# A change to a kernel

A Trainium2 kernel in raw Bass. Each change is traced through the code before it is run; then its result is given, and at the end why.

## The inputs

The reference program's inputs, by name, type and shape:

~~~text
L0_attn_a_x: float32 [4, 1024, 128]
L0_attn_a_Wqkv: float32 [384, 128]
L0_attn_a_bqkv: float32 [384]
L0_attn_a_Wo: float32 [128, 128]
L0_attn_a_bo: float32 [128]
L0_attn_b_W_in: float32 [2, 512, 128]
L0_attn_b_conv_w: float32 [2, 256, 4]
L0_attn_b_conv_b: float32 [2, 256]
L0_attn_b_W_x: float32 [2, 40, 256]
L0_attn_b_W_dt: float32 [2, 256, 8]
L0_attn_b_b_dt: float32 [2, 256]
L0_attn_b_A_log: float32 [2, 256, 16]
L0_attn_b_D: float32 [2, 256]
L0_attn_b_W_out: float32 [2, 128, 256]
L0_ffn_gate_weight: float32 [8, 128]
L0_ffn_shared_gate_up: float32 [1876, 128]
L0_ffn_shared_down: float32 [128, 938]
L0_ffn_experts_gate_up: float32 [8, 1876, 128]
L0_ffn_experts_down: float32 [8, 128, 938]
~~~

## The kernel

This version passes the check below. Parts that the changes do not touch are left out, as marked.

~~~python
from contextlib import ExitStack
import concourse.bass as bass
from concourse import mybir
import numpy as np
F32 = mybir.dt.float32
BF16 = mybir.dt.bfloat16
I32 = mybir.dt.int32
U32 = mybir.dt.uint32
ALU = mybir.AluOpType
ACT = mybir.ActivationFunctionType
AX = mybir.AxisListType
ds = bass.ds
P = 128
B, T, D = 4, 1024, 128
# ... lines 15 to 31 left out
CA = 4
LODGERS = 8
SLOTS = 2 * NT + E - 1
# ... lines 35 to 42 left out
NL, DI, NS, TAPS, RANK = 2, 256, 16, 4, 8
HALF = DI // P
STREAMS = 2
XR = 2 * NS + RANK
SEG = 512
def wait(eng, sem, value):
    if isinstance(value, int) and value <= 0:
        return
    eng.wait_ge(sem, value)
def hybrid_block_kernel(nc, a, out):
    ctx = ExitStack()
    with ctx:
# ... lines 55 to 58 left out
        X = sb("X", [P, NT * D])
        ident = sb("ident", [P, P])
# ... lines 61 to 68 left out
        before = sb("before", [P, P])
# ... lines 70 to 120 left out
        def inverses(dve, s_std, s_rstd, nth=1, of=whole):
# ... lines 122 to 124 left out
        def deviations(act, s_var, s_std, nth=1, of=whole):
# ... lines 126 to 129 left out
        def attention():
            scope = ExitStack()
            with scope:
                def tb(name, shape, dt=F32):
                    return sb(name, shape, dt, scope)
                def ts(name):
                    spent.append(sem("at_" + name, scope))
                    return spent[-1]
# ... lines 138 to 196 left out
                with nc.Block() as block:
# ... lines 198 to 279 left out
                    def _(dve):
# ... lines 281 to 289 left out
                        def body(n, r):
# ... lines 291 to 295 left out
                            if alive(n, r + 1):
# ... lines 297 to 300 left out
                                dve.tensor_tensor(sc[:].rearrange("p (g h) k -> p g h k", g=NG), score_ps[:, :, 0:HG * KW].rearrange("p g (h k) -> p g h k", h=HG),
                                                  mask[:, int(first), :].unsqueeze(1).unsqueeze(1).to_broadcast([P, NG, HG, KW]), ALU.add).then_inc(s_mask, 1)
# ... lines 303 to 348 left out
                    def _(pe):
# ... lines 350 to 366 left out
                        def body(n, r):
# ... lines 368 to 381 left out
                            if alive(n, r + 2):
# ... lines 383 to 386 left out
                                pe.transpose(qkv_ps[:, 0:P], xn[:, r % 2, :], ident[:]).then_inc(s_x_turned, 1)
# ... lines 388 to 431 left out
        def ffn(n):
            scope = ExitStack()
            with scope:
                def tb(name, shape, dt=F32):
                    return sb(f"f{n}_" + name, shape, dt, scope)
                def ts(name):
                    made = sem(f"f{n}_" + name, scope)
                    if n == 0:
                        spent_ffn.append(made)
                    return made
# ... lines 442 to 457 left out
                with inner:
# ... lines 459 to 527 left out
                    def run(fori, body, before=lambda m: None):
                        def turn(m):
# ... lines 530 to 538 left out
                    with nc.Block() as block:
                        @block.vector
                        def _(dve):
                            count = [0]
                            def own(ins):
                                count[0] += 1
                                ins.then_inc(s_r, 1)
# ... lines 546 to 550 left out
                            def normalise_rows(g):
                                for t in range(g * GROUP, (g + 1) * GROUP):
                                    ins = layernorm(dve, rows[:, t, :], t)
                                ins.then_inc(s_ln, 1)
# ... lines 555 to 584 left out
                            def count_tiles():
                                dve.wait_ge(s_count, 1)
                                own(dve.tensor_copy(sums[:], count_ps[:, 1]))
                                for e in range(E):
                                    ins = dve.tensor_tensor_scan(upto[:, :, e], ones_tile[:], sums[:, :, e], 0.0, ALU.mult, ALU.add)
# ... lines 590 to 621 left out
                            def mark(b):
# ... lines 623 to 627 left out
                                for k in range(2):
                                    ins = dve.tensor_tensor(marked[b % 2][:, :, k * SLOTS:(k + 1) * SLOTS], in_tile[b % 2], spread_out(marks[:, k, :], SLOTS), ALU.mult)
                                ins.then_inc(s_hot, 1)
# ... lines 631 to 691 left out
                            def combine(first, stop):
                                final = []
                                for j, g, w in SHARES[first:stop]:
# ... lines 695 to 697 left out
                                    ins = dve.scalar_tensor_tensor(X[:, j * D:(j + 1) * D], g[:, j, :], w[:, j:j + 1], X[:, j * D:(j + 1) * D],
                                                                   ALU.mult, ALU.add)
                                ins.then_inc(s_sum, 1)
# ... lines 701 to 713 left out
                        def _(act):
                            deviations(act, s_var, s_std)
                            def copy_columns(g):
                                act.wait_ge(s_turn, g + 1)
                                act.activation(cols[:, g * SEG:(g + 1) * SEG], (ta_ps, tb_ps)[g % 2][:], ACT.Copy).then_inc(s_cols, 1)
# ... lines 719 to 725 left out
                            def chunk(g, c, follows):
# ... lines 727 to 729 left out
                                act.activation(gates[chunk_rows(c), c % 2, :], up_ps[0:P if c < NC - 1 else ITAIL, 2 * (c % 2), :], ACT.Silu).then_inc(s_gS, 1)
                                if follows and c == 0:
                                    copy_out(g - 1)
                            def copy_out(g):
                                act.wait_ge(s_dS, g * NC + NC)
                                wait(act, s_tS, g)
                                act.activation(out_cols[:], y_ps[:], ACT.Copy).then_inc(s_yS, 1)
                            shared(chunk, copy_out, EARLY_GROUPS, beside)
                            act.wait_ge(s_route, 1)
                            act.activation(late_cols[:], cols[:, LATE_GROUPS[0] * SEG:GROUPS * SEG], ACT.Copy).then_inc(s_late, 1)
                            def next_columns(t, s):
                                act.wait_ge(s_tx, t + 1)
                                act.activation(xT[:, s, :], xt_ps[:, 0:P], ACT.Copy).then_inc(s_xT2, 1)
                            def body(t, s, i):
                                if exists(t):
                                    wait(act, s_hA, t)
                                    act.wait_ge(s_upA, t + 1)
                                    act.activation(gated[:, A], GATE_A, ACT.Silu).then_inc(s_gA, 1)
# ... lines 748 to 751 left out
                                    act.activation(gated[:, B_], GATE_B[:, 0:WB], ACT.Silu).then_inc(s_gB, 1)
                                    act.activation(gated[HIGH, Z], GATE_Z, ACT.Silu).then_inc(s_gZ, 1)
# ... lines 754 to 757 left out
                        def _(pe):
                            pe.wait_ge(experts_in, EXPERTS_IN)
                            def turn(g):
# ... lines 761 to 825 left out
                            def up(t, s, chunks):
                                for c in chunks:
                                    bank, col = (0, c * P) if c < CA else (2, (c - CA) * P)
# ... lines 829 to 841 left out
                            def turn_in(t, s):
                                pe.wait_ge(s_xin[s], (t - s) * 8 + 16)
                                pe.transpose(xt_ps[:, 0:P], xin[:, s, :], ident[:]).then_inc(s_tx, 1)
# ... lines 845 to 875 left out
                        def _(sp):
                            if n == 0:
                                for used in spent:
                                    sp.sem_clear(used)
# ... lines 880 to 882 left out
                            for c in range(QUARTERS):
                                j = slice(c * NT // QUARTERS, (c + 1) * NT // QUARTERS)
                                sp.wait_ge(s_ln, (c + 1) * GROUPS // QUARTERS)
                                sp.dma_start(tokens_out[n].rearrange("(t p) d -> p t d", p=P)[:, j, :], rows[:, j, :]).then_inc(s_written, 16)
                            for q in range(2):
                                sp.wait_ge(s_home[q], (SLOTS + 1 - q) // 2 * 16)
# ... lines 889 to 893 left out
                            if n == 1:
                                for c in range(QUARTERS):
                                    j = slice(c * NT // QUARTERS, (c + 1) * NT // QUARTERS)
                                    sp.wait_ge(s_sum, -(-2 * j.stop // COMBINED))
                                    if c == QUARTERS - 1:
                                        sp.wait_ge(s_xS, GROUPS)
                                    sp.dma_start(out.rearrange("(t p) d -> p t d", p=P)[:, j, :], X[:].rearrange("p (t d) -> p t d", d=D)[:, j, :]).then_inc(s_out, 16)
                                sp.wait_ge(s_out, 16 * QUARTERS)
                        @block.gpsimd
                        def _(pool):
# ... lines 904 to 934 left out
                            def turn(m):
# ... lines 936 to 950 left out
        def mamba():
            scope = ExitStack()
            with scope:
                def tb(name, shape, dt=F32):
                    return sb("m_" + name, shape, dt, scope)
                def ts(name):
                    return sem("m_" + name, scope)
                C = T // SEG
# ... lines 959 to 967 stand in the diff
                conv_w = tb("conv_w", [P, NL, TAPS, DI])
                gateT_w = tb("gateT_w", [P, NL * DI])
                conv_b = tb("conv_b", [P, NL * HALF])
                x_w = tb("x_w", [P, NL * HALF, XR])
                dt_w = tb("dt_w", [2 * NS + DT_ROWS, NL * DI])
                skip = tb("skip", [P, NL * HALF])
# ... lines 974 to 976 left out
                zu = tb("zu", [P, 2, 2 * HALF, SEG])
                parts = tb("parts", [3 * 32, 2, SEG], BF16)
                delta = tb("delta", [P, 2, HALF, SEG])
                delta_u = tb("delta_u", [P, 2, HALF, SEG])
# ... lines 981 to 984 left out
                def lodge(columns, rows=P):
                    room[0] += columns
                    return spare[0:rows, room[0] - columns:room[0]]
                xT = lodge(STREAMS * WIDE).rearrange("p (s t) -> p s t", s=STREAMS)
                hT = lodge(STREAMS * WIDE).rearrange("p (s t) -> p s t", s=STREAMS)
                c_rep = lodge(C_RING * C_GROUP * SEG).rearrange("p (r n t) -> p r n t", r=C_RING, n=C_GROUP)
                b_rep = lodge(len(AWAY) * SEG).rearrange("p (n t) -> p n t", n=len(AWAY))
                shift = lodge(NT)
                bc = lodge(SEG, 2 * NS + DT_ROWS)
                dA = lodge(DECAYS * HALF * SEG).rearrange("p (r h t) -> p r h t", r=DECAYS, h=HALF)
                in_wT = dA[:, 0].rearrange("p h t -> p (h t)")[:, 0:NL * DI]
                turned = lodge(HALF * SEG)
                xn = lodge(SEG)
# ... lines 998 to 1003 stand in the diff
                y = turned.rearrange("p (h t) -> p h t", h=HALF)
                ps = scope.enter_context(nc.psum_tensor("m_ps", [P, 8, SEG], F32))
                Y = ps[:, 0:HALF, :]
                PB = ps[:, HALF:HALF + B_RING * HALF, :].rearrange("p (r h) t -> p r h t", h=HALF)
                SIDES = ps[:, 6:8, :]
                SIDE0, SIDE1 = ps[:, 6, :], ps[:, 7, :]
                s_w_first, s_w, s_set, s_zero, s_conv_w = ts("w_first"), ts("w"), ts("set"), ts("zeroed"), ts("conv_w")
                s_stats, s_var, s_std, s_rstd = ts("stats"), ts("var"), ts("std"), ts("rstd")
                s_exp_A, s_neg_A = ts("exp_A"), ts("neg_A")
                s_ln, s_added = ts("ln"), ts("added")
                s_side0, s_side1, s_read0, s_read1 = ts("side0"), ts("side1"), ts("read0"), ts("read1")
                s_silu, s_rows, s_bc, s_rounded, s_less, s_parts = (ts(x) for x in ("silu", "rows", "bc", "rounded", "less", "parts"))
                s_soft, s_dt, s_dtu = ts("soft"), ts("dt"), ts("dtu")
                s_rows_out, s_b_rep, s_away, s_last, s_steps, s_shift = (ts(x) for x in ("rows_out", "b_rep", "away", "last", "steps", "shift"))
# ... lines 1018 to 1023 stand in the diff
                           (out_w[:].rearrange("p a d -> p (a d)"), "m_outT"), (spread[:], "m_spread"), (minus[:], "m_minus")]
                FIRST_WEIGHTS, WEIGHTS = 16 * (len(first_weights) + 1), 16 * len(weights)
                LEAD = 3
                lower = [(0, s, t) for t in range(B // STREAMS * C) for s in range(STREAMS)]
                upper = [(1, s, t) for l, s, t in lower]
                UNITS = lower[:LEAD] + [x for pair in zip(upper, lower[LEAD:]) for x in pair] + upper[len(lower) - LEAD:]
                N_UNITS = len(UNITS)
                STEPS = N_UNITS * NS
                TURNS = len(lower)
                def tokens(s, t):
                    return (t // C * STREAMS + s) * TPB + t % C * TILES
                def columns_in(U, k):
# ... lines 1036 to 1046 stand in the diff
                        uses0.append(("conv", V))
                        uses1.append(("conv", V))
# ... lines 1049 to 1064 stand in the diff
                nth_kept = {x: k for k, x in enumerate(kept)}
                with nc.Block() as block:
                    @block.sync
                    def _(sp):
                        sp.dma_start(conv_w[:].rearrange("p l k d -> p (l k d)"), a["m_taps"].to_broadcast([P, NL * TAPS * DI])).then_inc(s_w_first, 16)
                        for dst, name in first_weights:
                            sp.dma_start(dst, a[name]).then_inc(s_w_first, 16)
                        for dst, name in weights:
                            sp.dma_start(dst, a[name]).then_inc(s_w, 16)
                        for used in spent_ffn:
                            sp.sem_clear(used)
                        for V in range(N_UNITS):
                            sp.wait_ge(s_bc, V + 1)
                            if V >= 2:
                                for Q in range((V - 2) * GROUPS, (V - 1) * GROUPS):
                                    sp.wait_ge(s_c[Q % C_RING], 16 * (Q // C_RING + 1))
                                sp.wait_ge(s_b_rep, 16 * (V - 1))
# ... lines 1082 to 1088 stand in the diff
                                wait(sp, s_seen, (Q - C_RING + 1) * C_GROUP)
                                sp.dma_start(c_rep[:, Q % C_RING], rows_out[V % 2][at:at + C_GROUP, :].unsqueeze(0).to_broadcast([P, C_GROUP, SEG])).then_inc(s_c[Q % C_RING], 16)
                    @block.tensor
                    def _(pe):
                        def turn(k):
                            bank, s_side, s_read, nth = (SIDE0, s_side0, s_read0, nth0) if k < 2 else (SIDE1, s_side1, s_read1, nth1)
                            pe.wait_ge(s_ln, k + 1)
                            wait(pe, s_read, nth["turn", k])
                            for i in range(TILES):
                                mm = pe.transpose(bank[:, i * P:(i + 1) * P], xn[:, i * P:(i + 1) * P], ident[:])
                            mm.then_inc(s_side, 1)
                        def convolve(V, h, taps):
                            bank, s_side, s_read, nth = (SIDE0, s_side0, s_read0, nth0) if h == 0 else (SIDE1, s_side1, s_read1, nth1)
                            l = UNITS[V][0]
                            if taps[0] == 0:
                                wait(pe, s_read, nth["conv", V])
                                _, s, t = UNITS[V]
                                if l:
                                    pe.wait_ge(s_read0, nth0["out", UNITS.index((l - 1, s, t))] + 1)
                                elif V:
                                    k = lower.index(UNITS[V])
                                    if k == 1:
                                        pe.wait_ge(s_read0, nth0["turn", k] + 1)
                                    else:
                                        pe.wait_ge(s_read1, nth1["turn", k] + 1)
                            for k in taps:
                                mm = pe.matmul(bank, conv_w[:, l, k, h * P:(h + 1) * P], columns_in(V, k), start=(k == 0), stop=(k == TAPS - 1))
                            if taps[-1] == TAPS - 1:
# ... lines 1117 to 1123 stand in the diff
                            for h in range(HALF):
                                mm = pe.matmul(SIDE1[0:XR], x_w[:, l * HALF + h, :], u(V)[:, h, :], start=(h == 0), stop=(h == HALF - 1))
                            mm.then_inc(s_rows, 1)
                        def subtract(V, k):
                            pe.wait_ge(s_rounded, V * 2 + k + 1)
                            pe.matmul(SIDE1[0:32], minus[32 * k:32 * k + 32, :], parts[32 * k:32 * k + 32, V % 2, :], start=False, stop=True, skip_group_check=True).then_inc(s_less, 1)
                        def steps_of(V, h):
                            l = UNITS[V][0]
                            pe.wait_ge(s_bc, V + 1)
                            pe.wait_ge(s_read0, nth0[f"dt{h}", V])
                            pe.matmul(SIDE0, dt_w[2 * NS:2 * NS + DT_ROWS, l * DI + h * P:l * DI + (h + 1) * P], bc[2 * NS:2 * NS + DT_ROWS, :], start=True, stop=True).then_inc(s_side0, 1)
                        def gate(V, h):
                            bank, s_side, s_read, nth = (SIDE0, s_side0, s_read0, nth0) if h == 0 else (SIDE1, s_side1, s_read1, nth1)
                            l = UNITS[V][0]
                            pe.wait_ge(s_read, nth["gate", V])
                            if h:
                                pe.wait_ge(s_parts, V + 1)
                            pe.matmul(bank, gateT_w[:, l * DI + h * P:l * DI + (h + 1) * P], columns_in(V, HIST), start=True, stop=True).then_inc(s_side, 1)
                        def rows_b(G):
                            U, n = divmod(G, NS)
                            if n == 0:
                                pe.wait_ge(s_parts, U + 1)
                            if G == 1:
                                pe.wait_ge(s_dt, 1)
                            wait(pe, s_state, (G - B_RING + 1) * HALF)
# ... lines 1149 to 1154 stand in the diff
                            if n == 0:
                                wait(pe, s_turned, U)
                            for i in range(TILES):
                                for h in range(HALF):
                                    at = i % 2 * DI + h * P
                                    mm = pe.matmul(Y[:, i // 2, at:at + P], seen[:, n % SEEN, h, i * P:(i + 1) * P], ident[:], is_transpose=True,
# ... lines 1161 to 1168 left out
                        def turn_back(W):
                            pe.wait_ge(s_turned, W + 1)
                            if W + 2 < N_UNITS:
                                pe.wait_ge(s_read0, nth0["conv", W + 2] + 1)
                                pe.wait_ge(s_read1, nth1["conv", W + 2] + 1)
                            else:
                                pe.wait_ge(s_read0, nth0["out", W])
                                pe.wait_ge(s_read1, len(uses1))
# ... lines 1177 to 1181 left out
                        def project_out(W):
                            l = UNITS[W][0]
                            pe.wait_ge(s_y, W + 1)
# ... lines 1185 to 1191 left out
                            mm.then_inc(s_side0, 1)
                        turn(0)
                        pe.wait_ge(s_read0, nth0["turn", 0] + 1)
# ... lines 1195 to 1198 left out
                        turn(1)
                        pe.wait_ge(s_w, WEIGHTS)
                        rows_of(0)
                        pe.wait_ge(s_bc, 1)
                        for h in range(HALF):
                            mm = pe.matmul(PB[:, 1, h, :], dt_w[2 * NS:2 * NS + DT_ROWS, h * P:(h + 1) * P], bc[2 * NS:2 * NS + DT_ROWS, :], start=True, stop=True)
                        mm.then_inc(s_steps, 1)
                        subtract(0, 0)
                        subtract(0, 1)
# ... lines 1208 to 1213 stand in the diff
                            U, n = divmod(G, NS)
# ... lines 1215 to 1220 stand in the diff
                                if n in CONV1:
                                    convolve(V, 1, (2 * n - 4, 2 * n - 3))
                            if W >= 0:
                                if n == BACK:
                                    turn_back(W)
                                if n == OUT:
                                    project_out(W)
                            if V < N_UNITS:
                                if n == ROWS:
                                    rows_of(V)
                                if n in DT:
                                    steps_of(V, n - DT[0])
# ... lines 1233 to 1240 stand in the diff
                                if m >= 0 or U:
                                    accumulate(U * NS + m)
                        accumulate(STEPS - 2)
                        accumulate(STEPS - 1)
                        turn_back(N_UNITS - 1)
                        project_out(N_UNITS - 1)
                    @block.scalar
                    def _(act):
                        deviations(act, s_var, s_std)
                        def columns(k):
                            l, s, t = lower[k]
                            at = PAD + t % C * SEG
# ... lines 1253 to 1274 stand in the diff
                            act.activation(parts[32:64, V % 2, :], SIDE1[0:32], ACT.Copy).then_inc(s_rounded, 1)
                        def round_low(V):
                            act.wait_ge(s_less, V * 2 + 2)
                            act.activation(parts[64:96, V % 2, :], SIDE1[0:32], ACT.Copy).then_inc(s_parts, 1)
                        def steps_in(V, h):
                            act.wait_ge(s_side0, nth0[f"dt{h}", V] + 1)
                            act.activation(delta[:, V % 2, h, :], SIDE0, ACT.Relu)
                            act.activation(delta_u[:, V % 2, h, :], SIDE0, ACT.Abs).then_inc(s_read0, 1)
                        def soft(V):
                            act.wait_ge(s_read0, nth0["dt1", V] + 1)
                            act.activation(delta_u[:, V % 2], delta_u[:, V % 2], ACT.Exp, scale=-1.0).then_inc(s_soft, 1)
                            act.wait_ge(s_soft, V * 2 + 1)
                            act.activation(delta_u[:, V % 2], delta_u[:, V % 2], ACT.Ln, bias=1.0).then_inc(s_soft, 1)
                        def gated(V, h):
                            bank, s_side, s_read, nth = (SIDE0, s_side0, s_read0, nth0) if h == 0 else (SIDE1, s_side1, s_read1, nth1)
                            act.wait_ge(s_side, nth["gate", V] + 1)
                            act.activation(z(V)[:, h, :], bank, ACT.Copy).then_inc(s_read, 1)
                        def decays(G):
                            U, n = divmod(G, NS)
                            l = UNITS[U][0]
                            if n == 0:
                                act.wait_ge(s_dt, U + 1)
                            wait(act, s_state, (G - (B_RING if n in AWAY else DECAYS) + 1) * HALF)
# ... lines 1298 to 1303 stand in the diff
                                act.wait_ge(s_side0, nth0["out", U - 1] + 1)
                            act.activation(turned, Y.rearrange("p k t -> p (k t)"), ACT.Copy).then_inc(s_turned, 1)
                        def projected(W):
                            l, s, t = UNITS[W]
                            if l < NL - 1:
                                at = PAD + t % C * SEG
                                act.wait_ge(s_side0, nth0["out", W] + 1)
                                act.activation(hT[:, s, at:at + SEG], SIDE0, ACT.Copy).then_inc(s_read0, 1)
                        def normalise(k):
# ... lines 1313 to 1315 left out
                            for i in range(TILES):
                                j = tokens(s, t) + i
                                ins = act.activation(xn[:, i * P:(i + 1) * P], X[:, j * D:(j + 1) * D], ACT.Identity, scale=rstd[:, j:j + 1], bias=shift[:, j:j + 1])
                            ins.then_inc(s_ln, 1)
                        def keep(U, n):
                            l, s, t = UNITS[U]
                            act.wait_ge(s_state, (U * NS + n + 2) * HALF)
                            act.activation(last[:, l, s, :, n:n + 2].rearrange("p h n -> p n h"), state[:, n % RING:n % RING + 2, :, SEG - 1], ACT.Copy).then_inc(s_last, 1)
# ... lines 1324 to 1331 stand in the diff
                        act.wait_ge(s_steps, 1)
                        act.activation(delta_u[:, 0], PB[:, 1], ACT.Abs).then_inc(s_steps, 1)
                        act.wait_ge(s_steps, 2)
                        act.activation(delta_u[:, 0], delta_u[:, 0], ACT.Exp, scale=-1.0).then_inc(s_soft, 1)
                        act.wait_ge(s_soft, 1)
                        act.activation(delta_u[:, 0], delta_u[:, 0], ACT.Ln, bias=1.0).then_inc(s_soft, 1)
                        round_middle(0)
                        round_low(0)
                        columns(1)
                        act.wait_ge(s_neg_A, 1)
                        decays(0)
# ... lines 1343 to 1348 stand in the diff
                            if n % 2 == 0 and ((U, n - 2) in nth_kept if n else (W, NS - 2) in nth_kept):
                                keep(*((U, n - 2) if n else (W, NS - 2)))
                            for m in DECAYED[n]:
                                if m < NS or V < N_UNITS:
# ... lines 1353 to 1364 stand in the diff
                                if n == ROWS:
                                    round_high(V)
                                if n == DT[0]:
                                    steps_in(V, 0)
                                    round_middle(V)
                                if n == DT[1]:
                                    steps_in(V, 1)
                                    round_low(V)
                                if n == SOFT:
                                    soft(V)
                                if n in GATE:
                                    gated(V, n - GATE[0])
                            if n == TURN - 1 and U + 2 < TURNS:
# ... lines 1378 to 1383 stand in the diff
                        for pad in (xT, hT):
                            ins = pool.memset(pad[:, :, 0:PAD], 0.0)
                        ins.then_inc(s_zero, 1)
                        def add_input(k):
                            l, s, t = lower[k]
                            at = tokens(s, t) * D
                            pool.wait_ge(s_ln, k + 1)
                            pool.tensor_tensor(X[:, at:at + SEG], X[:, at:at + SEG], xn[:], ALU.add).then_inc(s_added, 1)
                        def drive(G):
                            U, n = divmod(G, NS)
                            pool.wait_ge(s_dtu, U + 1)
                            pool.wait_ge(s_b_rep, 16 * (U + 1))
                            wait(pool, s_state, (G - DECAYS + 1) * HALF)
                            pool.tensor_tensor(dA[:, n % DECAYS], delta_u[:, U % 2], b_rep[:, AWAY.index(n), :].unsqueeze(1).to_broadcast([P, HALF, SEG]), ALU.mult).then_inc(s_away, 1)
# ... lines 1398 to 1400 left out
                        for G in range(STEPS):
                            U, n = divmod(G, NS)
                            Q = G // C_GROUP
                            if n % C_GROUP == 0:
                                pool.wait_ge(s_c[Q % C_RING], 16 * (Q // C_RING + 1))
                            pool.wait_ge(s_state, (G + 1) * HALF)
                            wait(pool, s_acc, G - SEEN + 1)
                            pool.tensor_tensor(seen[:, n % SEEN], state[:, n % RING], c_rep[:, Q % C_RING, n % C_GROUP, :].unsqueeze(1).to_broadcast([P, HALF, SEG]), ALU.mult).then_inc(s_seen, 1)
# ... lines 1409 to 1413 left out
                            if n == DELTA and V < N_UNITS:
                                pool.wait_ge(s_soft, V * 2 + 2)
                                pool.tensor_tensor(delta[:, V % 2], delta[:, V % 2], delta_u[:, V % 2], ALU.add).then_inc(s_dt, 1)
                            if n == DELTA_U and V < N_UNITS:
                                pool.wait_ge(s_dt, V + 1)
                                pool.tensor_tensor(delta_u[:, V % 2], delta[:, V % 2], u(V), ALU.mult).then_inc(s_dtu, 1)
# ... lines 1420 to 1422 left out
                    def _(dve):
                        variances(dve, s_stats, s_var)
                        inverses(dve, s_std, s_rstd)
                        def normalise(k):
                            l, s, t = lower[k]
                            if k:
                                dve.wait_ge(s_side0, nth0["turn", k - 1] + 1)
                                dve.wait_ge(s_added, k)
                            for i in range(TILES):
                                ins = layernorm(dve, xn[:, i * P:(i + 1) * P], tokens(s, t) + i)
                            ins.then_inc(s_ln, 1)
                        def drive(G):
                            U, n = divmod(G, NS)
                            if n == 0:
                                dve.wait_ge(s_dtu, U + 1)
                            dve.wait_ge(s_b, nth_drive[G] + 1)
                            dve.tensor_tensor(PB[:, n % B_RING], delta_u[:, U % 2], PB[:, n % B_RING], ALU.mult).then_inc(s_drive, 1)
                        def scan(G, h):
                            U, n = divmod(G, NS)
                            l, s, t = UNITS[U]
                            in_sbuf, in_psum = dA[:, n % DECAYS, h, :], PB[:, n % B_RING, h, :]
                            if n in AWAY:
# ... lines 1445 to 1451 stand in the diff
                            if t % C:
                                dve.wait_ge(s_last, nth_kept[UNITS.index((l, s, t - 1)), n // 2 * 2] + 1)
                                before_ = last[:, l, s, h, n:n + 1]
# ... lines 1455 to 1461 stand in the diff
                            if l == NL - 1:
                                at = tokens(s, t)
                                dve.wait_ge(s_added, min(2 * t + s + 1, TURNS))
                                dve.wait_ge(s_side0, nth0["out", W] + 1)
                                dve.tensor_tensor(X[:, at * D:at * D + SEG], X[:, at * D:at * D + SEG], SIDE0, ALU.add).then_inc(s_read0, 1)
                                dve.wait_ge(s_read0, nth0["out", W] + 1)
                                for i in range(TILES):
# ... lines 1469 to 1472 left out
                        for l in range(NL):
                            dve.tensor_tensor(conv_w[:, l], conv_w[:, l], in_wT[:, l * DI:(l + 1) * DI].unsqueeze(1).to_broadcast([P, TAPS, DI]), ALU.mult).then_inc(s_conv_w, 1)
                        normalise(1)
                        dve.memset(bc[2 * NS:2 * NS + DT_ROWS, :], 1.0).then_inc(s_zero, 1)
                        for lh in range(NL * HALF):
                            dve.tensor_scalar(skip_diag[:, lh, :], ident[:], skip[:, lh:lh + 1], None, ALU.mult).then_inc(s_set, 1)
# ... lines 1479 to 1481 left out
                        dve.scalar_tensor_tensor(delta[:, 0], PB[:, 1], 0.0, delta_u[:, 0], ALU.max, ALU.add).then_inc(s_dt, 1)
                        dve.wait_ge(s_dt, 1)
                        dve.tensor_tensor(delta_u[:, 0], delta[:, 0], u(0), ALU.mult).then_inc(s_dtu, 1)
                        drive(0)
                        for G in range(STEPS):
                            U, n = divmod(G, NS)
                            wait(dve, s_seen, G - RING + 1)
                            if G >= RING and ((G - RING) // NS, (G - RING) % NS // 2 * 2) in nth_kept:
                                dve.wait_ge(s_last, nth_kept[(G - RING) // NS, (G - RING) % NS // 2 * 2] + 1)
# ... lines 1491 to 1507 left out
def lay_out(v):
# ... lines 1509 to 1517 left out
    gate, up = np.split(gate_up, 2, 2)
# ... lines 1519 to 1567 left out
~~~

## The check

Each version is built for the chip and then run in the instruction-level simulator with its race detector on. The run must end, and the outputs must be finite and agree with the reference within bounds. A version can fail by a data race, a semaphore race, a deadlock, NaN or inf, wrong values, a read of memory that it has not written, or a refusal by the build. The simulator fills memory that was never written with NaN and refuses most reads of bytes that still belong to an earlier tile.

## Change 1, to the kernel above

~~~diff
--- before.py
+++ after.py
@@ -959,9 +959,11 @@
                 HIST = TAPS - 1
                 PAD = 4
                 WIDE = PAD + T
-                RING, DECAYS, B_RING, SEEN, C_GROUP, C_RING = 4, 8, 2, 4, 4, 3
-                AWAY = (4, 8, 12)
-                AWAY_AT = {15: 4, 3: 8, 6: 12}
+                RING, DECAYS, B_RING, SEEN, C_GROUP, C_RING, SCALED = 4, 8, 2, 4, 2, 4, 2
+                AWAY = (4, 12)
+                AWAY_AT = {15: 4, 6: 12}
+                ACROSS = (2, 5, 7, 10, 13, 15)
+                ACROSS_AT = {15: 2, 1: 5, 3: 7, 8: 10, 10: 13, 13: 15}
                 TILES = SEG // P
                 DT_ROWS = RANK + 1
                 GROUPS = NS // C_GROUP
@@ -998,6 +1000,9 @@
                 skip_diag = lodge(NL * HALF * P).rearrange("p (a d) -> p a d", d=P)
                 last = lodge(NL * STREAMS * HALF * NS).rearrange("p (l s h n) -> p l s h n", l=NL, s=STREAMS, h=HALF)
                 decay = lodge(NL * HALF * NS)
+                across = lodge(TILES * DI).rearrange("p (i d) -> p i d", d=DI)
+                b_across = lodge(TILES * NS)
+                scaled = lodge(SCALED * TILES * DI).rearrange("p (r i d) -> p r i d", r=SCALED, d=DI)
                 rows_out = [nc.dram_tensor(f"m_rows_{k}", (2 * NS, SEG), F32, kind="Internal").ap() for k in range(2)]
                 z = lambda U: zu[:, 1 - U % 2, 0:HALF, :]
                 u = lambda U: zu[:, U % 2, HALF:2 * HALF, :]
@@ -1018,6 +1023,7 @@
                 s_c = [ts(f"c{r}") for r in range(C_RING)]
                 s_b, s_drive, s_decay, s_state, s_seen, s_acc = ts("b"), ts("drive"), ts("decay"), ts("state"), ts("seen"), ts("acc")
                 s_turned, s_back, s_y = ts("turned"), ts("back"), ts("y")
+                s_scaled, s_upright = ts("scaled"), ts("upright")
                 first_weights = [(in_wT, "m_inT"), (conv_b[:], "m_conv_b"), (skip[:], "m_skip"), (decay, "m_A_log")]
                 weights = [(gateT_w[:], "m_gateT"),
                            (x_w[:].rearrange("p a r -> p (a r)"), "m_xT"), (dt_w[2 * NS:2 * NS + DT_ROWS, :], "m_dtT"),
@@ -1036,11 +1042,11 @@
                     l, s, t = UNITS[U]
                     at = PAD + t % C * SEG - HIST + k
                     return (xT if l == 0 else hT)[:, s, at:at + SEG]
-                CONV0, CONV1, Y_COPY, BACK, SILU, OUT, ROWS, DT, SOFT, SKIP, DELTA, DELTA_U, GATE, TURN = (0, 1), (2, 3), 2, 4, 4, 5, 6, (7, 8), 9, (9, 10), 9, 11, (11, 12), 13
-                DECAYED = [[2, 3], [5], [6], [4], [], [7, 9], [10], [8], [11], [], [13], [12, 14], [15], [], [NS], [NS + 1]]
+                CONV0, CONV1, Y_COPY, BACK, SILU, OUT, ROWS, DT, SOFT, SKIP, DELTA, DELTA_U, GATE, B_TURN, TURN, DU_TURN = (0, 1), (2, 3), 2, 4, 4, 5, 6, (7, 8), 9, (9, 10), 9, 11, (11, 12), 12, 13, 14
+                DECAYED = [[2, 3], [5], [6], [4], [], [7, 8], [9], [10], [11], [], [13], [12, 14], [15], [], [NS], [NS + 1]]
                 ADDED = [[-2], [-1], [], [0], [1], [2], [3], [4], [5], [6], [7], [8], [9], [10, 11], [12], [13]]
-                uses0 = [("turn", 0), ("conv", 0), ("turn", 1), ("gate", 0)]
-                uses1 = [("conv", 0), ("gate", 0)]
+                uses0 = [("turn", 0), ("conv", 0), ("turn", 1), ("gate", 0), ("b", 0), ("du", 0)]
+                uses1 = [("conv", 0), ("gate", 0), ("du", 0)]
                 for U in range(N_UNITS):
                     V = U + 1
                     if V < N_UNITS:
@@ -1049,16 +1055,19 @@
                     if U:
                         uses0.append(("out", U - 1))
                     if V < N_UNITS:
-                        uses0 += [("dt0", V), ("dt1", V), ("gate", V)]
+                        uses0 += [("dt0", V), ("dt1", V), ("gate", V), ("b", V), ("du", V)]
                         uses1.append(("gate", V))
                     if U + 2 < TURNS:
                         uses1.append(("turn", U + 2))
+                    if V < N_UNITS:
+                        uses1.append(("du", V))
                 uses0.append(("out", N_UNITS - 1))
                 nth0 = {use: k for k, use in enumerate(uses0)}
                 nth1 = {use: k for k, use in enumerate(uses1)}
                 decayed = [0, 1] + [U * NS + m for U in range(N_UNITS) for n in range(NS) for m in DECAYED[n] if U * NS + m < STEPS]
                 nth_decay = {G: k for k, G in enumerate(decayed)}
-                driven = [G for G in range(STEPS) if G % NS not in AWAY]
+                driven = [G for G in range(STEPS) if G % NS not in AWAY + ACROSS]
+                nth_across = {G: k for k, G in enumerate(G for G in range(STEPS) if G % NS in ACROSS)}
                 nth_drive = {G: k for k, G in enumerate(driven)}
                 nth_away = {G: k for k, G in enumerate(G for G in range(STEPS) if G % NS in AWAY)}
                 kept = [(U, n) for U in range(N_UNITS) if UNITS[U][2] % C < C - 1 for n in range(0, NS, 2)]
@@ -1082,7 +1091,7 @@
                             sp.dma_start(rows_out[V % 2], bc[0:2 * NS, :]).then_inc(s_rows_out, 16)
                             sp.wait_ge(s_rows_out, 16 * (V + 1))
                             wait(sp, s_away, len(AWAY) * V)
-                            sp.dma_start(b_rep, rows_out[V % 2][AWAY[0]:NS:AWAY[0], :].unsqueeze(0).to_broadcast([P, len(AWAY), SEG])).then_inc(s_b_rep, 16)
+                            sp.dma_start(b_rep, rows_out[V % 2][AWAY[0]:NS:AWAY[1] - AWAY[0], :].unsqueeze(0).to_broadcast([P, len(AWAY), SEG])).then_inc(s_b_rep, 16)
                             for g in range(GROUPS):
                                 Q = V * GROUPS + g
                                 at = NS + g * C_GROUP
@@ -1117,7 +1126,7 @@
                                 mm.then_inc(s_side, 1)
                         def rows_of(V):
                             l = UNITS[V][0]
-                            pe.wait_ge(s_silu, V + 1)
+                            pe.wait_ge(s_read0, nth0["conv", V] + 1)
                             pe.wait_ge(s_read1, nth1["conv", V] + 1)
                             if V >= 2:
                                 pe.wait_ge(s_y, V - 1)
@@ -1149,6 +1158,30 @@
                             for h in range(HALF):
                                 mm = pe.matmul(PB[:, n % B_RING, h, :], spread[:, n * P:(n + 1) * P], parts[:, U % 2, :], start=True, stop=True)
                             mm.then_inc(s_b, 1)
+                        def turn_b(V):
+                            pe.wait_ge(s_bc, V + 1)
+                            pe.wait_ge(s_read0, nth0["b", V])
+                            for i in range(TILES):
+                                mm = pe.transpose(SIDE0[:, i * NS:(i + 1) * NS], bc[0:NS, i * P:(i + 1) * P], ident[0:NS, 0:NS])
+                            mm.then_inc(s_side0, 1)
+                        def turn_delta_u(V):
+                            pe.wait_ge(s_dtu, V + 1)
+                            pe.wait_ge(s_read0, nth0["du", V])
+                            pe.wait_ge(s_read1, nth1["du", V])
+                            for k, s_side in enumerate((s_side0, s_side1)):
+                                for i in range(k * 2, k * 2 + 2):
+                                    for h in range(HALF):
+                                        at = i % 2 * DI + h * P
+                                        mm = pe.transpose(SIDES[:, k, at:at + P], delta_u[:, V % 2, h, i * P:(i + 1) * P], ident[:])
+                                mm.then_inc(s_side, 1)
+                        def upright(G):
+                            U, n = divmod(G, NS)
+                            pe.wait_ge(s_scaled, nth_across[G] + 1)
+                            pe.wait_ge(s_state, (G - B_RING + 1) * HALF)
+                            for h in range(HALF):
+                                for i in range(TILES):
+                                    mm = pe.transpose(PB[:, n % B_RING, h, i * P:(i + 1) * P], scaled[:, nth_across[G] % SCALED, i, h * P:(h + 1) * P], ident[:])
+                            mm.then_inc(s_upright, 1)
                         def accumulate(G):
                             U, n = divmod(G, NS)
                             pe.wait_ge(s_seen, G + 1)
@@ -1208,6 +1241,8 @@
                         rows_b(0)
                         for h in range(HALF):
                             gate(0, h)
+                        turn_b(0)
+                        turn_delta_u(0)
                         pe.wait_ge(s_set, NL * HALF)
                         pe.wait_ge(s_conv_w, NL)
                         for G in range(STEPS):
@@ -1215,6 +1250,8 @@
                             V, W = U + 1, U - 1
                             if G + 1 in nth_drive:
                                 rows_b(G + 1)
+                            if G + 1 in nth_across:
+                                upright(G + 1)
                             if V < N_UNITS:
                                 if n in CONV0:
                                     convolve(V, 0, (2 * n, 2 * n + 1))
@@ -1233,8 +1270,12 @@
                                     subtract(V, n - DT[0])
                                 if n in GATE:
                                     gate(V, n - GATE[0])
+                                if n == B_TURN:
+                                    turn_b(V)
                             if n == TURN and U + 2 < TURNS:
                                 turn(U + 2)
+                            if n == DU_TURN and V < N_UNITS:
+                                turn_delta_u(V)
                             if n in SKIP:
                                 add_skip(U, n - SKIP[0])
                             for m in ADDED[n]:
@@ -1253,22 +1294,23 @@
                             bank, s_side, s_read, nth = (SIDE0, s_side0, s_read0, nth0) if k < 2 else (SIDE1, s_side1, s_read1, nth1)
                             act.wait_ge(s_side, nth["turn", k] + 1)
                             act.activation(xT[:, s, at:at + SEG], bank, ACT.Copy).then_inc(s_read, 1)
-                        def convolved(V, h):
-                            bank, s_side, s_read, nth = (SIDE0, s_side0, s_read0, nth0) if h == 0 else (SIDE1, s_side1, s_read1, nth1)
-                            lh = UNITS[V][0] * HALF + h
-                            act.wait_ge(s_side, nth["conv", V] + 1)
-                            act.activation(u(V)[:, h, :], bank, ACT.Identity, bias=conv_b[:, lh:lh + 1]).then_inc(s_read, 1)
                         def silu(V):
-                            act.wait_ge(s_read0, nth0["conv", V] + 1)
-                            act.wait_ge(s_read1, nth1["conv", V] + 1)
-                            both = zu[:, V % 2] if V else u(V)
-                            act.activation(both, both, ACT.Silu).then_inc(s_silu, 1)
+                            l = UNITS[V][0]
+                            for h, (s_side, s_read, nth) in enumerate(((s_side0, s_read0, nth0), (s_side1, s_read1, nth1))):
+                                act.wait_ge(s_side, nth["conv", V] + 1)
+                                act.activation(u(V)[:, h, :], SIDES[:, h, :], ACT.Silu, bias=conv_b[:, l * HALF + h:l * HALF + h + 1]).then_inc(s_read, 1)
+                            if V:
+                                silu_gate(V - 1)
                             act.preload_act_table_set("natural_log_exp_and_others")
+                        def silu_gate(U):
+                            act.wait_ge(s_read0, nth0["gate", U] + 1)
+                            act.wait_ge(s_read1, nth1["gate", U] + 1)
+                            act.activation(z(U), z(U), ACT.Silu).then_inc(s_silu, 1)
                         def round_high(V):
                             act.wait_ge(s_rows, V + 1)
                             wait(act, s_rows_out, 16 * V)
                             act.activation(bc[0:XR], SIDE1[0:XR], ACT.Copy).then_inc(s_bc, 1)
-                            wait(act, s_b, (V - 1) * (NS - len(AWAY)))
+                            wait(act, s_b, (V - 1) * (NS - len(AWAY) - len(ACROSS)))
                             act.activation(parts[0:32, V % 2, :], SIDE1[0:32], ACT.Copy).then_inc(s_rounded, 1)
                         def round_middle(V):
                             act.wait_ge(s_less, V * 2 + 1)
@@ -1298,6 +1340,24 @@
                             for h in range(HALF):
                                 lhn = (l * HALF + h) * NS + n
                                 act.activation(PB[:, n % B_RING, h, :] if n in AWAY else dA[:, n % DECAYS, h, :], delta[:, U % 2, h, :], ACT.Exp, scale=decay[:, lhn:lhn + 1]).then_inc(s_decay, 1)
+                        def columns_b(V):
+                            act.wait_ge(s_side0, nth0["b", V] + 1)
+                            wait(act, s_scaled, len(ACROSS) * V)
+                            act.activation(b_across, SIDE0[:, 0:TILES * NS], ACT.Copy).then_inc(s_read0, 1)
+                        def delta_u_across(V):
+                            wait(act, s_scaled, len(ACROSS) * V)
+                            for k, (s_side, s_read, nth) in enumerate(((s_side0, s_read0, nth0), (s_side1, s_read1, nth1))):
+                                act.wait_ge(s_side, nth["du", V] + 1)
+                                act.activation(across[:, k * 2:k * 2 + 2, :].rearrange("p i d -> p (i d)"), SIDES[:, k, :], ACT.Copy).then_inc(s_read, 1)
+                        def scale(G):
+                            U, n = divmod(G, NS)
+                            k = nth_across[G]
+                            act.wait_ge(s_read0, nth0["du", U] + 1)
+                            act.wait_ge(s_read1, nth1["du", U] + 1)
+                            wait(act, s_upright, k - SCALED + 1)
+                            for i in range(TILES):
+                                ins = act.activation(scaled[:, k % SCALED, i, :], across[:, i, :], ACT.Copy, scale=b_across[:, i * NS + n:i * NS + n + 1])
+                            ins.then_inc(s_scaled, 1)
                         def turn_y(U):
                             act.wait_ge(s_acc, (U + 1) * NS)
                             if U:
@@ -1324,8 +1384,6 @@
                         columns(0)
                         act.wait_ge(s_w_first, FIRST_WEIGHTS)
                         act.activation(decay[:], decay[:], ACT.Exp).then_inc(s_exp_A, 1)
-                        for h in range(HALF):
-                            convolved(0, h)
                         silu(0)
                         act.wait_ge(s_zero, 2)
                         round_high(0)
@@ -1343,6 +1401,9 @@
                         decays(1)
                         for h in range(HALF):
                             gated(0, h)
+                        columns_b(0)
+                        delta_u_across(0)
+                        scale(ACROSS[0])
                         for G in range(STEPS):
                             U, n = divmod(G, NS)
                             V, W = U + 1, U - 1
@@ -1353,12 +1414,11 @@
                                     decays(U * NS + m)
                             if n == Y_COPY and W >= 0:
                                 turn_y(W)
-                            if V < N_UNITS:
-                                if n == Y_COPY:
-                                    convolved(V, 0)
-                                if n == SILU:
-                                    convolved(V, 1)
+                            if n == SILU:
+                                if V < N_UNITS:
                                     silu(V)
+                                else:
+                                    silu_gate(U)
                             if n == ROWS and W >= 0:
                                 projected(W)
                             if V < N_UNITS:
@@ -1378,6 +1438,15 @@
                                 normalise(U + 2)
                             if n == TURN and U + 2 < TURNS:
                                 columns(U + 2)
+                            if n in ACROSS_AT:
+                                m = ACROSS_AT[n] + (NS if ACROSS_AT[n] < n else 0)
+                                if U * NS + m < STEPS:
+                                    scale(U * NS + m)
+                            if V < N_UNITS:
+                                if n == TURN:
+                                    columns_b(V)
+                                if n == DU_TURN:
+                                    delta_u_across(V)
                         turn_y(N_UNITS - 1)
                     @block.gpsimd
                     def _(pool):
@@ -1445,7 +1514,10 @@
                                 dve.wait_ge(s_away, nth_away[G] + 1)
                                 decay_, drive_ = in_psum, in_sbuf
                             else:
-                                dve.wait_ge(s_drive, nth_drive[G] + 1)
+                                if n in ACROSS:
+                                    dve.wait_ge(s_upright, nth_across[G] + 1)
+                                else:
+                                    dve.wait_ge(s_drive, nth_drive[G] + 1)
                                 decay_, drive_ = in_sbuf, in_psum
                             dve.wait_ge(s_decay, nth_decay[G] * HALF + h + 1)
                             before_ = 0.0
@@ -1455,7 +1527,7 @@
                             dve.tensor_tensor_scan(state[:, n % RING, h, :], decay_, drive_, before_, ALU.mult, ALU.add).then_inc(s_state, 1)
                         def gate_y(W):
                             dve.wait_ge(s_back, W + 1)
-                            dve.wait_ge(s_silu, min(W + 2, N_UNITS))
+                            dve.wait_ge(s_silu, W + 1)
                             dve.tensor_tensor(y, z(W), SIDES, ALU.mult).then_inc(s_y, 1)
                         def add_out(W):
                             l, s, t = UNITS[W]
~~~

### Trace

1. Hunks in order.
 - Constants: C_GROUP 4→2, C_RING 3→4, AWAY (4,12), new ACROSS (2,5,7,10,13,15) with ACROSS_AT, SCALED=2.
 - Buffers: across, b_across and scaled are lodged in `spare`.
 - Semaphores: s_scaled, s_upright.
 - Schedule: B_TURN 12, DU_TURN 14, DECAYED; "b" and "du" join uses0, "du" joins uses1; driven shrinks.
 - SP: b_rep row stride. PE: rows_of wait, turn_b, turn_delta_u, upright.
 - ACT: convolved merges into silu, silu_gate is split off, round_high's count changes, and columns_b, delta_u_across and scale are added.
 - DVE: scan waits s_upright for ACROSS; gate_y waits W+1.

2. Space. c_rep goes from 6144 to 4096 columns and b_rep from 1536 to 1024, saving 2560. across 1024 + b_across 64 + scaled 2048 = 3136. Net +576 columns, 2304 bytes. The size of `spare` is left out, so the total cannot be formed.

3. DMA side. `AWAY[0]:NS:AWAY[1] - AWAY[0]` is 4:16:8, rows 4 and 12: two rows, matching b_rep. GROUPS=8. Q=4 reuses slot 0 after s_seen ≥ (4-4+1)*2=2, which is steps 0 and 1, the contents of Q=0. Pool waits s_c[0] ≥ 32 for Q=4. Could the increments of Q=4 meet the wait for Q=0? Pool passes Q=0's wait before it raises s_seen to 2, and only then is Q=4 issued; the one-semaphore-in-flight hazard is absent.

4. Away slots. Steps 4 and 12 both put the drive in dA slot 4. drive(12) waits s_state (12-7)*2=10, so step 4 is scanned. Drive 20 waits 26, so step 12 is scanned. b_rep for V waits s_away 2*V, both away drives per unit.

5. DECAYED lists 2,3,5,6,4,7,8,9,10,11,13,12,14,15,16,17: each residue once, each before its step. decays(4) into PB slot 0 waits s_state 6, so step 2 (upright in slot 0) is consumed. decays(12) waits 22, so step 10 is consumed. rows_b(6) waits 10, after scan 4 has read slot 0. `nth_decay` follows the same issue order.

6. Ring `scaled`. scale(k) waits s_upright k-1, so upright k-2, the previous holder of slot k%2, is done. upright waits s_scaled k+1. upright(5) waits s_state 8, so step 3 has left slot 1; upright(2) waits 2, step 0 gone. Each scan waits `s_upright, nth_across[G] + 1`.

7. Can PE and ACT block each other? ACT issues scale(5) at n=1, (7) at 3, (10) at 8, (13) at 10, (15) at 13, next (2) at 15. PE needs them at n=4, 6, 9, 12, 14 and next 1. scale(10) needs upright(5), from PE n=4. scale(15) needs upright(10), from PE n=9. Next (5) needs upright(15), from PE n=14. ACT n=8 waits only on PE dt1 and subtract at n=8, which precede upright(10) at PE n=9. ACT n=13 waits on turn (PE 13) and turn_b (PE 12). ACT n=14 waits on turn_delta_u (PE 14), which needs s_dtu from Pool n=11. No cycle appears.

8. Counts on the side banks. uses0 per unit: conv V, out U-1, dt0, dt1, gate, b, du. PE issue: conv n=0–1, out 5, dt 7–8, gate 11, b 12, du 14; same order. uses1: conv 2–3, gate 12, turn 13, du 14; same order. At start turn_b(0) waits s_read0 4 (turn0, conv0, turn1, gate0), and turn_delta_u(0) waits 5 and s_read1 2. ACT issues columns_b(0), then delta_u_across(0), then scale(2). The last unit adds no b or du; turn_back's `nth0["out", W]` includes the final du, and `len(uses1)` includes it too.

9. b_across and across. columns_b(V) waits s_scaled 6V. At n=13 scale(15) stands before columns_b in the loop body, so six scales of unit U are issued before that wait. scale waits s_read0 du+1 and s_read1 du+1, after the writes of b_across and both halves of across. That closes the read-after-write on one engine, which queue order alone would not.

10. Layout. turn_delta_u puts tokens on partitions, channels at `i % 2 * DI + h * P`, so across is [token, i, d]. b_across column i*16+n is B_n for tile i, since bc[0:16] holds B. scaled[:, slot, i, h*P:] turned back lands at PB[n%2, h, i*P]: delta_u*B in channel-by-token form. The values match the old drive. turn_b reads 16 partitions from 0 with ident[0:16,0:16]; its fp32 output is 64 columns of one bank, legal.

11. bc and delta_u reuse. round_high(V+1) overwrites bc after ACT's columns_b(V) waited for turn_b(V). steps_in(V+2) overwrites delta_u after ACT waited for its transposes. round_high's s_b count: driven steps 0,1,3,6,8,9,11,14 are 8 per unit, equal to 16-2-6.

12. The silu change. Removed: the s_silu wait in rows_of. u(V) is now written by the two activations that raise s_read0 and s_read1, and rows_of waits on both. Pool's u(V) read at n=11 follows s_soft, downstream of rows_of. silu(V) at n=4 waits conv0 and conv1 (PE n=3), and turn_back at PE n=4 waits for both reads. silu_gate(U) writes zu[1-U%2], the same half as before; it runs once per unit, the last through the else branch. gate_y(W) waits W+1, exactly silu_gate(W). Would any unseen early waiter on s_silu ≥ 1 block, now that the first increment comes at n=4? The DVE lines before `delta[:, 0]` are left out, so this stays open without evidence against it.

13. Operand legality. `ACT.Copy` with a [128,1] SBUF scale is new. The Trainium skill on ScalarE says scale may be a per-partition pointer for any table; its activation-table page notes that Copy gets its own operand handling without giving a restriction. A mild risk.

14. PSUM banks. upright writes banks 2–3 or 4–5 while DVE reads the other pair. Its own pair is protected by the s_state wait. subtract's accumulation in bank 7 (n=6 to 8) has no new write there before n=14.

15. Weighing. No printed line yields a fault. The riskiest new access is the rewrite of b_across and across for the next unit, closed by `wait(act, s_scaled, len(ACROSS) * V)` with scale(15) issued first. What remains is the unseen size of `spare`, unseen s_silu and drive lines, and the Copy scale. The forecast is a pass.

Verdict before the run: it passes the check (chance of passing: 80 in 100).

### Result

The version passed the check. It also gave the right result on a Trainium2 chip.

## Why change 1 passed

A near version deadlocked:

~~~text
DeadlockException: Deadlock detected!
simulate(): machine quiescent with 6 timeline(s) still parked — deadlock:
  Core 0: ACT waits for an instruction of its own.
  The program has branches, so an instruction said to be still to come may never run.
  Core 0: ACT is stuck at I-10938 (Activation, kernel.py:1346): m_scaled (Sem228) is 5 and must be >= 6. ACT I-10945 (Activation, kernel.py:1359) would add 1, but comes 5 instructions after this wait, on the same engine; 90 more instructions would add to it.
[cut]
~~~

From that version to this one:

~~~diff
--- before.py
+++ after.py
@@ -1439,4 +1439,8 @@
                             if n == TURN and U + 2 < TURNS:
                                 columns(U + 2)
+                            if n in ACROSS_AT:
+                                m = ACROSS_AT[n] + (NS if ACROSS_AT[n] < n else 0)
+                                if U * NS + m < STEPS:
+                                    scale(U * NS + m)
                             if V < N_UNITS:
                                 if n == TURN:
@@ -1444,8 +1448,4 @@
                                 if n == DU_TURN:
                                     delta_u_across(V)
-                            if n in ACROSS_AT:
-                                m = ACROSS_AT[n] + (NS if ACROSS_AT[n] < n else 0)
-                                if U * NS + m < STEPS:
-                                    scale(U * NS + m)
                         turn_y(N_UNITS - 1)
                     @block.gpsimd
~~~

The most fragile order is in the scalar loop at n = 13, where `columns_b(V)` must not overwrite `b_across` before unit U's six scales have read it. Its guard is `wait(act, s_scaled, len(ACROSS) * V)`: 6 for V = 1.

The increments come from the same engine. `scale(ACROSS[0])` runs before the loop. `ACROSS_AT` then issues steps 5, 7, 10, 13 and 15 at n = 1, 3, 8, 10 and 13. The sixth shares its iteration with `columns_b(1)`. Here the `if n in ACROSS_AT:` block stands above `columns_b(V)`, so all six are issued before the wait.

The near version had the block below. Its message says `m_scaled` "is 5 and must be >= 6", and that the next increment comes "5 instructions after this wait, on the same engine". ACT cannot pass the wait to reach its own sixth increment. The pair is named by the message.

The deciding rule comes from the code and the message: an in-order queue must issue every increment of its own that its wait needs ahead of that wait. The Trainium skill on PSUM calls the ScalarE queue strict FIFO.

The rewrite of `across` at n = 14 also waits for six, already reached, and the next unit's `scale(2)` follows at n = 15, gated by `nth0["du", U] + 1` and `nth1["du", U] + 1`.

The trace in hindsight. The forecast was right. Step 9 decided it: it placed scale(15) ahead of `columns_b(V)` and counted six scales before the wait, exactly what the near version lacks.

Step 7 is false in "ACT n=8 waits only on PE dt1 and subtract". At U = 0, n = 8, ACT also waits `s_state` 16 in `keep(0, 6)`, `s_state` 8 in `decays(11)` and `s_upright` 2 in `scale(10)`. None closes a cycle.

Doubts left open rested on unprinted lines: the size of `spare` (step 2) and early waits on `s_silu` (step 12). The pass settles both, and the correct chip run also settles the per-partition scale on `ACT.Copy` (step 13).

To carry over. When a buffer's refill waits for a count that the same in-order engine increments, count the increments issued before that wait in the iteration where both fall, including the textual order of the blocks inside it.
